# A change to a kernel

A Trainium2 kernel in raw Bass. Each change is traced through the code before it is run; then its result is given, and at the end why.

## The inputs

From the reference program:

~~~python
kernel_name = 'mk_vit_tower_cls_d1_tok_img2048_r4_cd61d4'
~~~

The reference program's inputs, by name, type and shape:

~~~text
x: float32 [16, 256, 64, 2]
cls_tok: float32 [1, 1, 512]
L0_tok_log_dt: float32 [256]
L0_tok_B_ri: float32 [256, 64, 2]
L0_tok_inv_A_real: float32 [256, 64]
L0_tok_A_imag: float32 [256, 64]
L0_attn_gamma: float32 [512]
L0_attn_beta: float32 [512]
L0_attn_W_in: float32 [512, 384]
L0_attn_b_in: float32 [384]
L0_attn_W_out: float32 [128, 512]
L0_attn_b_out: float32 [512]
L0_attn_W_skip: float32 [512, 512]
L0_attn_b_skip: float32 [512]
L0_ffn_gate_w: float32 [512, 8]
L0_ffn_w_gate: float32 [8, 512, 352]
L0_ffn_w_up: float32 [8, 512, 352]
L0_ffn_w_down: float32 [8, 352, 512]
L0_ffn_sw_gate: float32 [512, 704]
L0_ffn_sw_up: float32 [512, 704]
L0_ffn_sw_down: float32 [704, 512]
~~~

## The kernel

This version passes the check below. Parts that the changes do not touch are left out, as marked.

~~~python
import concourse.bass as bass
from concourse import mybir
from contextlib import ExitStack
F32 = mybir.dt.float32
F16 = mybir.dt.float16
I32 = mybir.dt.int32
ALU = mybir.AluOpType
ACT = mybir.ActivationFunctionType
AX = mybir.AxisListType
P = 128
B, T, N, D = 16, 256, 64, 512
S = 128
E, H = 8, 352
HS = 2 * H
EPS = 1e-5
KD = D // P
J = T // 2
NB = 8
NA = D // NB
TC = 16
JC = TC // 2
NCH = T // TC
TOK = B * TC
TILES = 1 + 2 * NCH
SHM = 5
SHT = HS - SHM * P
KH = (H + P - 1) // P
HK = [min(P, H - i * P) for i in range(KH)]
SW, SX, SY = 64.0, 256.0, 4.0
SXW = 1.0 / (SX * SW)
CAP = ((B * T + 1 + P - 1) // P + 1) * P
NSLOT = (2 * (B * T + 1) + E * (P - 1)) // P + 1
NSLOT += NSLOT % 2
ZERO = E * CAP
DUMP = ZERO + P
NR = DUMP + 2 * P
UG = (KD // 2) * 2 * 2 * H
UD = KH * 2 * (D // 2)
UW = UG + UD
NBUF = 4
PER_POOL, PER_DVE = 13, 51
def at_least(eng, sem, value):
    if isinstance(value, int) and value <= 0:
        return
    eng.wait_ge(sem, value)
def apart(eng, sem):
    eng.sem_inc(sem, 1)
class Chain:
    def __init__(self, eng, sem):
        self.eng, self.sem, self.n = eng, sem, 0
        self.loop = None
    def value(self):
        if self.loop is None:
            return self.n
        i, first, start, per = self.loop
        return (i - first) * per + self.n
    def do(self, ins):
        ins.then_inc(self.sem, 1)
        self.n += 1
    def sync(self):
        self.eng.wait_ge(self.sem, self.value())
    def link(self, ins):
        self.do(ins)
        self.sync()
    def enter(self, i, first, per):
        self.loop = (i, first, self.n, per)
    def leave(self, trips):
        i, first, start, per = self.loop
        assert self.n - start == per, ("instructions in the loop", self.n - start)
        self.n = start + per * trips
        self.loop = None
def vit_tower(nc, x, cls_tok, log_dt, b_ri, inv_a_real, a_imag, gamma, beta, w_in, b_in, w_out, b_out,
              w_skip, b_skip, gate_w, w_gate, w_up, w_down, sw_gate, sw_up, sw_down, out):
    top = ExitStack()
    def sem(name):
        return top.enter_context(nc.semaphore(name))
    def sb_in(stack):
        return lambda name, shape, dt: stack.enter_context(nc.sbuf_tensor(name, shape, dt))
    hs_d = nc.dram_tensor("h_tok", [NCH, TOK, D], F32).ap()
    xs_d = nc.dram_tensor("x_slots", [NR, 2 * D], F16).ap()
    ys_d = nc.dram_tensor("y_slots", [NSLOT * P, D], F32).ap()
    rs_d = nc.dram_tensor("resid", [TILES * P, D], F32).ap()
    w16_d = nc.dram_tensor("w_halves", [2 * E, P, UW], F16).ap()
    with top:
        keep = sb_in(top)
        psum = [top.enter_context(nc.psum_tensor(f"bank{i}", [P, D], F32)) for i in range(8)]
# ... lines 87 to 115 left out
        with ExitStack() as ph0:
# ... lines 117 to 149 left out
            def rows(w):
                return w.rearrange("(k p) n -> p k n", p=P)
# ... lines 152 to 184 left out
            def staged(i):
                kind, src, n = jobs[i]
                k = src.shape[1]
                if kind == "d2":
                    return st[i % 2][SHT:2 * SHT, 0:1, 0:n]
                return st[i % 2][:, 0:k, 0:n]
            block = ph0.enter_context(nc.Block())
            @block.sync
            def _(sp):
                sp.dma_start(dtj[:], log_dt.rearrange("(j t) -> j t", t=2)).then_inc(p_in, 16)
                sp.dma_start(aj[:, 0, :], inv_a_real.rearrange("(j t) n -> j (t n)", t=2)).then_inc(p_in, 16)
                sp.dma_start(aj[:, 1, :], a_imag.rearrange("(j t) n -> j (t n)", t=2)).then_inc(p_in, 16)
                sp.dma_start(bj[:], b_ri.rearrange("(j t) n r -> j (t n) r", t=2)).then_inc(p_in, 16)
                sp.dma_start(gam[:], gamma.rearrange("(k p) -> p k", p=P), allow_slow_non_contiguous=True).then_inc(p_in, 16)
                sp.dma_start(bet[:], beta.rearrange("(k p) -> p k", p=P), allow_slow_non_contiguous=True).then_inc(p_in, 16)
                sp.dma_start(bin_[:], b_in.rearrange("(k p) -> p k", p=P), allow_slow_non_contiguous=True).then_inc(p_in, 16)
                sp.dma_start(bo[:, 0, :], b_out.rearrange("(a n) -> a n", a=1)).then_inc(p_in, 16)
                sp.dma_start(bo[:, 1, :], b_skip.rearrange("(a n) -> a n", a=1)).then_inc(p_in, 16)
                sp.dma_start(xj[:].rearrange("j c n r -> j c (n r)"),
                             x.rearrange("c (j t) n r -> j c (t n r)", t=2)).then_inc(p_x, 16)
                for i, (kind, src, n) in enumerate(jobs):
                    at_least(sp, st_lo, i - 1)
                    if i == 2:
                        sp.wait_ge(p_cb, 1)
                    sp.dma_start(staged(i), src).then_inc(st_in[i % 2], 16)
                sp.wait_ge(p_gp, 5)
                sp.dma_start(xs_d[ZERO:ZERO + P, :], zrow[:]).then_inc(p_z, 16)
                sp.wait_ge(p_z, 16)
            @block.gpsimd
            def _(gp):
                nc.gpsimd.memset(ident16[:], 0.0).then_inc(p_gp, 1)
                nc.gpsimd.memset(identf[:], 0.0).then_inc(p_gp, 1)
                nc.gpsimd.memset(tri[:], 1.0).then_inc(p_gp, 1)
                nc.gpsimd.memset(ones16[:], 1.0).then_inc(p_gp, 1)
                nc.gpsimd.memset(zrow[:], 0.0).then_inc(p_gp, 1)
                nc.gpsimd.memset(ones_row[:], 1.0).then_inc(p_gp, 1)
                gp.wait_ge(p_gp, 6)
                for m in (ident16, identf):
                    nc.gpsimd.affine_select(out=m[:], in_=m[:], compare_op=ALU.not_equal, fill=1.0, base=0,
                                            pattern=[[-1, P]], channel_multiplier=1).then_inc(p_gp, 1)
                nc.gpsimd.affine_select(out=tri[:], in_=tri[:], compare_op=ALU.is_gt, fill=0.0, base=0,
                                        pattern=[[1, P]], channel_multiplier=-1).then_inc(p_gp, 1)
                nc.gpsimd.iota(io[:], pattern=[[0, 2], [1, E]], base=0, channel_multiplier=0).then_inc(p_gp, 1)
                nc.gpsimd.iota(pi[:], pattern=[[0, 1]], base=0, channel_multiplier=1).then_inc(p_gp, 1)
            @block.scalar
            def _(act):
                act.wait_ge(p_in, 9 * 16)
                nc.scalar.activation(pw_[:, 0, 0:2], dtj[:], ACT.Exp).then_inc(p_act, 1)
                nc.scalar.activation(pw_[:, 1, :], aj[:, 0, :], ACT.Exp).then_inc(p_act, 1)
                for i, (kind, src, n) in enumerate(jobs):
                    act.wait_ge(st_in[i % 2], 16 * (i // 2 + 1))
                    if kind == "win":
                        act.wait_ge(p_bw, 1)
                    nc.scalar.activation(half(kind, 0), staged(i), ACT.Copy, scale=SW).then_inc(st_hi, 1)
            @block.tensor
            def _(pe):
                pe.wait_ge(p_gp, 8)
                pe.wait_ge(st_in[0], 16)
                pe.wait_ge(p_in, 9 * 16)
                for m in range(3):
                    for k in range(KD):
                        last = nc.tensor.matmul(psum[7][:, m:m + 1], st[0][:, k, m * S:(m + 1) * S],
                                                bet[:, k:k + 1], start=(k == 0), stop=(k == KD - 1))
                last.then_inc(p_cb, 1)
                pe.wait_ge(p_ct, 1)
                for r in range(2):
                    last = nc.tensor.transpose(psum[0][:, r * J:(r + 1) * J], dj[:, r, :], identf[:])
                last.then_inc(p_tp, 1)
                pe.wait_ge(p_ct, 2)
                for g in range(8):
                    r, c0 = g // 4, (g % 4) * 4
                    if g >= 1:
                        at_least(pe, p_te, g)
                    for c in range(4):
                        last = nc.tensor.transpose(psum[1 + g % 2][:, c * J:(c + 1) * J],
                                                   cj[:, r, c0 + c, :], identf[:])
                    last.then_inc(p_tp, 1)
            @block.vector
            def _(v):
                ch = Chain(v, p_v)
                link = ch.link
                TT, TS, STT = nc.vector.tensor_tensor, nc.vector.tensor_scalar, nc.vector.scalar_tensor_tensor
# ... lines 267 to 333 left out
                def cmul(dst, a, b, n):
                    m = lambda i: mtmp[:, i].rearrange("p r (n j) -> p r n j", j=J)[:, :, 0:n, :]
                    for r in range(2):
                        w = b[:, r:r + 1].rearrange("p r (o j) -> p r o j", o=1).broadcast_to([P, 2, n, J])
                        (ch.do if r == 0 else link)(TT(m(r), a, w, ALU.mult))
                    ch.do(TT(dst[:, 0], m(0)[:, 0], m(1)[:, 1], ALU.subtract))
                    link(TT(dst[:, 1], m(0)[:, 1], m(1)[:, 0], ALU.add))
# ... lines 341 to 401 left out
        BX = [psum[0], psum[3]]
        BU = [psum[1], psum[2]]
        BD, BS, BY, BG, BB = psum[3], psum[4], psum[5], psum[6], psum[7]
# ... lines 405 to 457 left out
        LAST = NCH + 1
        clampc = lambda k: k if not isinstance(k, int) else min(k, NCH)
        def iterate(eng, body, chain=None, per=None):
            body(-1)
            for k in range(LOOP0):
                body(k)
            with eng.Fori(LOOP0, LOOP1) as k:
                if chain is not None:
                    chain.enter(k, LOOP0, per)
                body(k)
            if chain is not None:
                chain.leave(LOOP1 - LOOP0)
            for k in range(LOOP1, LAST + 1):
                body(k)
        has = lambda k: not isinstance(k, int) or 0 <= k <= NCH
        htok = lambda k: not isinstance(k, int) or 1 <= k <= NCH
        rows_of = lambda k: (0 if isinstance(k, int) and k == 0 else k * 2 - 1)
        with nc.Block() as block:
            @block.sync
            def _(sp):
                w_g = w_gate.rearrange("e (s k p) n -> (e s) p k n", s=2, p=P)
                w_u = w_up.rearrange("e (s k p) n -> (e s) p k n", s=2, p=P)
                one = lambda ap, u: ap[bass.ds(u, 1)]
                def load_unit(u):
                    for g, w in enumerate((w_g, w_u)):
                        sp.dma_start(rgu[:, g], one(w, u).rearrange("u p k n -> (u p) k n")).then_inc(c_wi, 16)
                    e, c = u // 2, u % 2 * (D // 2)
                    src = w_down[bass.ds(e, 1), :, bass.ds(c, D // 2)].rearrange("e h d -> (e h) d")
                    sp.dma_start(rdn[:, 0:2, :], src[0:2 * P].rearrange("(k p) d -> p k d", p=P)).then_inc(c_wi, 16)
                    sp.dma_start(rdn[0:HK[2], 2, :], src[2 * P:H]).then_inc(c_wi, 16)
                def store_unit(u):
                    dst = one(w16_d, u).rearrange("u p n -> (u p) n")
                    sp.dma_start(dst[:, 0:UG], hgu[:].rearrange("p k h n -> p (k h n)")).then_inc(c_wo, 16)
                    sp.dma_start(dst[:, UG:UW], hdn[:].rearrange("p k h n -> p (k h n)")).then_inc(c_wo, 16)
                def body(k):
                    if htok(k + 1):
                        n = k + 1
                        sp.wait_ge(c_hst, n * NB * 16)
                        at_least(sp, c_prom, n)
                        sp.wait_ge(c_lo2, n)
                        src = hs_d[bass.ds(n - 1, 1)].rearrange("q (i p) d -> p (q i) d", p=P)
                        sp.dma_start(hx[:], src).then_inc(c_hx, 16)
                    elif k + 1 == 0:
                        sp.dma_start(hx[:, 0, :], cls_tok.rearrange("a b d -> (a b) d").broadcast_to([P, D])).then_inc(c_hx, 16)
                    if htok(k - 1):
                        sp.wait_ge(c_wl, k - 1)
                        store_unit(k - 2)
                    if htok(k):
                        load_unit(k - 1)
                    if has(k - 1):
                        n = k - 1
                        sp.wait_ge(c_dev, (n + 1) * 2)
                        r0 = rows_of(n)
                        dst = rs_d[bass.ds(r0 * P, tiles(n) * P)].rearrange("(i p) d -> p i d", p=P)
                        sp.dma_start(dst, r_o[:, 0:tiles(n), :]).then_inc(c_ro, 16)
                    if htok(k + 2):
                        n = k + 2
                        sp.wait_ge(c_toke, n * 2)
                        dst = hs_d[bass.ds(n - 1, 1)].rearrange("q (c t) (b a) -> b (q c) t a", t=TC, a=NA)
                        for b in range(NB):
                            sp.dma_start(dst[b], hst[b * B:(b + 1) * B].rearrange("c j t a -> c (j t) a")).then_inc(c_hst, 16)
                iterate(sp, body)
                sp.wait_ge(c_ro, 16 * (NCH + 1))
                sp.wait_ge(c_wo, 32 * NCH)
            @block.gpsimd
            def _(gp):
                ch = Chain(gp, c_p)
                gp.wait_ge(c_cst, 1)
                def link(ins):
                    ch.link(ins)
                    apart(gp, c_sep)
                TT, TS = nc.gpsimd.tensor_tensor, nc.gpsimd.tensor_scalar
                link(nc.gpsimd.memset(pwc[:, 0, :], -0.5))
                link(nc.gpsimd.memset(pwc[:, 1, :], 0.5))
                def body(k):
                    if has(k + 1):
                        n = k + 1
                        gp.wait_ge(c_st2, n + 1)
                        at_least(gp, c_xf2, n)
                        at_least(gp, c_prom, n)
                        apart(gp, c_sep)
                        link(TS(sc[:, 0, :], mv[:, 0, :, 1], EPS, None, ALU.add))
                        link(TT(sc[:, 1, :], sc[:, 0, :], pwc[:, 0, :], ALU.pow))
                        link(TT(sc[:, 2, :], sc[:, 1, :], sc[:, 1, :], ALU.mult))
                        link(TT(sc[:, 2, :], sc[:, 2, :], mv[:, 0, :, 1], ALU.mult))
                        link(TS(sc[:, 2, :], sc[:, 2, :], EPS, None, ALU.add))
                        link(TT(sc[:, 3, :], sc[:, 2, :], pwc[:, 0, :], ALU.pow))
                        link(TT(sc[:, 4, :], sc[:, 2, :], pwc[:, 1, :], ALU.pow))
                        link(TS(sc[:, 4, :], sc[:, 4, :], SXW, None, ALU.mult))
                        link(TT(sc[:, 3, :], sc[:, 3, :], sc[:, 1, :], ALU.mult))
                        TS(sc[:, 3, :], sc[:, 3, :], SX, None, ALU.mult).then_inc(c_pw2, 1)
                    if has(k - 1):
                        n = k - 1
                        gp.wait_ge(c_sl, n + 1)
                        gp.wait_ge(c_hi3, n * 2 + 2)
                        gp.wait_ge(c_lo3, n * 2 + 2)
                        apart(gp, c_sep)
                        for i in range(tiles(n)):
                            for c in range(2):
                                nc.gpsimd.indirect_dma_start(
                                    out=xs_d, out_offset=bass.IndirectOffsetOnAxis(ap=sl[:, i, c:c + 1], axis=0),
                                    in_=x3r[:, i].rearrange("p h d -> p (h d)"), in_offset=None,
                                ).then_inc(c_sca, 32 // tiles(n))
                    if has(k):
                        n, nt = k, tiles(k)
                        for i in range(nt):
                            gp.wait_ge(c_st3, n * 2 + (i + 1) * 2 // nt)
                            at_least(gp, c_xf3, n * 2)
                            apart(gp, c_sep)
                            link(TS(sc[:, 5, i:i + 1], mv[:, 1, i, 1:2], EPS, None, ALU.add))
                            link(TT(sc[:, 6, i:i + 1], sc[:, 5, i:i + 1], pwc[:, 0, 0:1], ALU.pow))
                            TS(sc[:, 6, i:i + 1], sc[:, 6, i:i + 1], SX, None, ALU.mult).then_inc(c_pw3, 2 // nt)
                    if htok(k):
                        gp.wait_ge(c_wh, k)
                        for g in range(2):
                            TT(hgu[:, :, 1, g * H:(g + 1) * H], rgu[:, g], hgu[:, :, 0, g * H:(g + 1) * H], ALU.subtract)
                        TT(hdn[:, 0:2, 1, :], rdn[:, 0:2, :], hdn[:, 0:2, 0, :], ALU.subtract)
                        TT(hdn[0:HK[2], 2, 1, :], rdn[0:HK[2], 2, :], hdn[0:HK[2], 2, 0, :], ALU.subtract).then_inc(c_wl, 1)
                iterate(gp, body, ch, PER_POOL)
                gp.wait_ge(c_cst, 3)
                for e in range(E):
                    nc.gpsimd.indirect_dma_start(
                        out=xs_d, out_offset=bass.IndirectOffsetOnAxis(ap=zi[:, e:e + 1], axis=0),
                        in_=zrow[:], in_offset=None).then_inc(c_sca, 16)
                gp.wait_ge(c_sca, 64 * (NCH + 1) + 16 * E)
            @block.tensor
            def _(pe):
                MM = nc.tensor.matmul
                def split3(dst, stat_of, mov_of, steps):
                    last = None
                    parts = [(0, 0), (0, 1), (1, 0)]
                    for s_, step in enumerate(steps):
                        for a, b in parts:
                            last = MM(dst, stat_of(step, a), mov_of(step, b),
                                      start=(s_ == 0 and a + b == 0), stop=(s_ == len(steps) - 1 and a == 1))
                    return last
                def transposes(bank, rows):
                    for h in range(2):
                        for c in range(KD):
                            last = nc.tensor.transpose(bank[:].bitcast(F16)[:, (h * KD + c) * P:(h * KD + c + 1) * P],
                                                       rows[:, h, c * P:(c + 1) * P], ident16[:])
                    return last
                def features(k, half):
                    n = k + 2
                    pe.wait_ge(c_tokp, n)
                    if not isinstance(k, int) or k >= 1:
                        pe.wait_ge(c_gm, k * 6)
                    for j in range(4 * half, 4 * half + 4):
                        o = j % 4 * 2 * NA
                        for f in range(2):
                            last = MM(BU[half][:, o:o + 2 * NA], pp[:, f, j].rearrange("p b c -> p (b c)"),
                                      ea[:, f, j].rearrange("p t a -> p (t a)"), start=(f == 0), stop=(f == 1))
                    last.then_inc(c_tokm, 1)
                def rows3(n, i):
                    done = n * 2 + (2 if tiles(n) == 1 else i + 1)
                    pe.wait_ge(c_hi3, done)
                    pe.wait_ge(c_lo3, done)
                    if i == 1 and has(n - 1):
                        pe.wait_ge(c_dev, n * 2)
                    if has(n + 1):
                        pe.wait_ge(c_e2, (n + 2) * 2)
                    transposes(BX[i], x3r[:, i]).then_inc(c_t3, 2 // tiles(n))
                def body(k):
                    if has(k - 1):
# ... lines 622 to 624 left out
                        for m in range(SHM + 1):
# ... lines 626 to 636 left out
                            if m == 3:
                                pe.wait_ge(c_m, n + 1)
                                MM(BS[:, 256:256 + 2 * E], tri[:], m16[:].rearrange("p i e -> p (i e)"), start=True, stop=True)
                                MM(BS[:, 288:288 + 2 * E], ones16[:], m16[:].rearrange("p i e -> p (i e)"),
                                   start=True, stop=True).then_inc(c_rk, 1)
                    def project(i):
# ... lines 643 to 649 left out
                        split3(BS[:], lambda s_, a: x2T[:, a, s_, t], lambda s_, b: wskip[:, s_, b, :], range(KD))
                        MM(BY[:], yT[:, 0, t], wout[:, 0, :], start=True, stop=False)
                        MM(BY[:], yT[:, 0, t], wout[:, 1, :], start=False, stop=False)
                        MM(BY[:], yT[:, 1, t], wout[:, 0, :], start=False, stop=False)
                        MM(BY[:], ones_row[:], brow[:, 0, :], start=False, stop=False)
                        MM(BY[:], ones_row[:], brow[:, 1, :], start=False, stop=True).then_inc(c_out, 2 // tiles(n))
                    def shared_down(i):
                        n = k - 1
                        if i == 0:
                            pe.wait_ge(c_gl, k * 6)
                        at_least(pe, c_dev, n * 2 + i)
                        t = slice(i * P, (i + 1) * P)
                        for m in range(SHM + 1):
                            p0 = 0 if m < SHM else SHT
                            for a, b in ((0, 0), (0, 1), (1, 0)):
                                last = MM(BD[:], gT[p0:P, m, a, t], wsd[p0:P, m, b, :], start=(m == 0 and a + b == 0),
                                          stop=(m == SHM and a == 1))
                        last.then_inc(c_dn, 2 // tiles(n))
# ... lines 668 to 711 left out
            def _(act):
                A = nc.scalar.activation
                def rows_hi(n, i):
                    nt = tiles(n)
                    act.wait_ge(c_xf3, n * 2 + (i + 1) * 2 // nt)
                    if i == 0:
                        at_least(act, c_sca, n * 64)
                    A(x3r[:, i, 0, :], xf[:, i, :], ACT.Copy).then_inc(c_hi3, 2 // nt)
                def tok_out(n, half):
                    act.wait_ge(c_tokm, n * 2 - 1 + half)
                    A(hst[:, half * 4:half * 4 + 4].rearrange("p j t a -> p (j t a)"), BU[half][:], ACT.Copy).then_inc(c_toke, 1)
                def silu(n, m):
                    w = cols(n)
                    act.wait_ge(c_up, n * 6 + m + 1)
                    at_least(act, c_gm, n * 6 + m - 1)
                    p1 = P if m < SHM else SHT
                    A(sgs[P - p1:P, m % 2, 0:w], BU[m % 2][0:p1, 0:w], ACT.Silu, scale=SXW).then_inc(c_sg, 1)
                def ghigh(n, m):
                    w, p0 = cols(n), (0 if m < SHM else SHT)
                    act.wait_ge(c_gm, n * 6 + m + 1)
                    at_least(act, c_dn, n * 2)
                    A(gT[p0:P, m, 0, 0:w], gf[p0:P, m % 2, 0:w], ACT.Copy).then_inc(c_gh, 1)
                def body(k):
# ... lines 735 to 771 left out
                    def rows_t(i):
                        nt = tiles(k)
                        act.wait_ge(c_t3, k * 2 + (i + 1) * 2 // nt)
                        A(x3T[:, :, :, i * P:(i + 1) * P].rearrange("p h k t -> p (h k) t"),
                          BX[i][:].bitcast(F16).rearrange("p (c t) -> p c t", t=P), ACT.Copy).then_inc(c_e3, 2 // nt)
# ... lines 777 to 784 left out
                    if htok(k):
# ... lines 786 to 788 left out
                        A(rdn[:, 0:2, :], rdn[:, 0:2, :], ACT.Copy, scale=SW)
                        A(rdn[0:HK[2], 2, :], rdn[0:HK[2], 2, :], ACT.Copy, scale=SW).then_inc(c_ws, 1)
                    if has(k) and tiles(k) == 2:
                        rows_t(1)
# ... lines 793 to 798 left out
                    if htok(k):
# ... lines 800 to 802 left out
                        A(hdn[:, 0:2, 0, :], rdn[:, 0:2, :], ACT.Copy)
                        A(hdn[0:HK[2], 2, 0, :], rdn[0:HK[2], 2, :], ACT.Copy).then_inc(c_wh, 1)
                act.wait_ge(c_cst, 2)
                iterate(act, body)
            @block.vector
            def _(v):
                ch = Chain(v, c_v)
                link = ch.link
                TT, TS, STT = nc.vector.tensor_tensor, nc.vector.tensor_scalar, nc.vector.scalar_tensor_tensor
                RED = nc.vector.tensor_reduce
                def tok_e(n, part):
                    j = bass.ds((n - 1) * JC, JC)
                    shape = [P, JC, NB, NB]
                    gq = lambda r: pg[:, r, :, j].rearrange("p q (j o) -> p j q o", o=1).broadcast_to(shape)
# ... lines 817 to 830 left out
                def tok_p(n, f):
                    if f < 4:
                        j = bass.ds((n - 1) * JC, JC)
                        shape = [P, JC, NB, B]
                        c_, h_ = ((0, 0), (1, 1), (0, 1), (1, 0))[f]
# ... lines 836 to 850 left out
                def glow(n, m):
                    w, p0 = cols(n), (0 if m < SHM else SHT)
                    v.wait_ge(c_gh, n * 6 + m + 1)
                    TT(gT[p0:P, m, 1, 0:w], gf[p0:P, m % 2, 0:w], gT[p0:P, m, 0, 0:w], ALU.subtract).then_inc(c_gl, 1)
                def gprod(n, m):
                    w, p0 = cols(n), (0 if m < SHM else SHT)
                    v.wait_ge(c_sg, n * 6 + m + 1)
                    at_least(v, c_gl, n * 6 + m - 1)
                    u = BU[m % 2][:, TOK:TOK + w] if m < SHM else BU[m % 2][SHT:P, 0:w]
                    STT(gf[p0:P, m % 2, 0:w], u, SXW, sgs[p0:P, m % 2, 0:w], ALU.mult, ALU.mult).then_inc(c_gm, 1)
                def choose(n):
# ... lines 862 to 867 left out
                    link(TS(f(r(0)), BS[:, 0:nt * E], SXW, None, ALU.mult))
                    ch.do(nc.vector.tensor_copy(logits[:, bass.ds(rows_of(n), nt), :], r(0)))
                    for c in range(2):
                        link(RED(q(c), r(0), AX.X, ALU.max))
# ... lines 872 to 875 left out
                        if c == 0:
                            link(STT(f(r(0)), f(oh[:, 0, 0:nt, :]), -3e38, f(r(0)), ALU.mult, ALU.add))
                    ch.do(nc.vector.tensor_copy(top_l[:, bass.ds(rows_of(n), nt), :],
                                                rm[:, 0:2, 0:nt].rearrange("p c i -> p i c")))
                    if nt == 1:
                        link(TS(oh[:, :, 0, :], oh[:, :, 0, :], mask0[:, 0:1], None, ALU.mult))
                    TT(m16[:, 0:nt, :], oh[:, 0, 0:nt, :], oh[:, 1, 0:nt, :], ALU.add).then_inc(c_m, 1)
                def place(n):
# ... lines 884 to 892 left out
                    both = rm[:, 4:6, 0:nt].rearrange("p c i -> p i c")
                    dst = slots[:, bass.ds(rows_of(n), nt), :]
                    if nt == 1:
                        link(TT(rm[:, 7, :], rm[:, 4:6, 0], dump_s[:], ALU.add))
# ... lines 897 to 920 left out
                def normed(n, i):
                    nt = tiles(n)
                    v.wait_ge(c_pw3, n * 2 + (i + 1) * 2 // nt)
                    if has(n + 1):
                        v.wait_ge(c_lo2, n + 2)
                    TS(xf[:, i, :], h2[:, i, :], mv[:, 1, i, 0:1], sc[:, 6, i:i + 1], ALU.subtract,
                       ALU.mult).then_inc(c_xf3, 2 // nt)
                def rows_lo(n, i):
                    nt = tiles(n)
                    v.wait_ge(c_hi3, n * 2 + (i + 1) * 2 // nt)
                    TT(x3r[:, i, 1, :], xf[:, i, :], x3r[:, i, 0, :], ALU.subtract).then_inc(c_lo3, 2 // nt)
# ... lines 932 to 1016 left out
                link(nc.vector.memset(ea[:].rearrange("p f j t a -> p (f j t a)"), 0.0))
                nc.vector.memset(hdn[HK[2]:P, 2, :, :], 0.0).then_inc(c_cst, 1)
                nc.vector.memset(m16[:], 0.0).then_inc(c_cst, 1)
                v.wait_ge(c_cst, 2)
                for f in range(5):
                    tok_e(1, f)
                iterate(v, body, ch, PER_DVE)
                v.wait_ge(c_sl, NCH + 1)
                TS(zi[:], run[:], pcol[:, 0:1], None, ALU.add).then_inc(c_cst, 1)
        phase1.close()
        wts = keep("wts", [P, TILES, 2], F32)
        tbl = keep("tbl", [P, 3, NSLOT], I32)
        with ExitStack() as ph2:
            t2 = sb_in(ph2)
            wexp = t2("wexp", [P, 2 * E, UW], F16)
            xr = [t2(f"xr{b}", [P, 2, D], F16) for b in range(2)]
            yo = [t2(f"yo{b}", [P, D], F32) for b in range(2)]
            xT = t2("xT", [P, 2, KD, P], F16)
            sg = t2("sg", [P, H], F32)
            gx = t2("gx", [P, H], F32)
            gh = t2("gh", [P, 2, H], F16)
            gT2 = t2("gT2", [P, 2, KH, P], F16)
            io1 = t2("io1", [P, TILES], I32)
            io2 = t2("io2", [P, NSLOT], I32)
            jf = t2("jf", [P, TILES], F32)
            jn = t2("jn", [P, NSLOT], F32)
            cmp1 = t2("cmp1", [P, E, TILES], F32)
            cmp2 = t2("cmp2", [P, NSLOT, E], F32)
            cmp3 = t2("cmp3", [P, NSLOT, E], F32)
            used = t2("used", [P, 3, E], F32)
            jt = t2("jt", [P, 6, NSLOT], F32)
            lx = t2("lx", [P, TILES, E + 1], F32)
            lt = t2("lt", [P, TILES], F32)
            rg = t2("rg", [P, TILES, 2], F32)
            rh = t2("rh", [P, TILES, 2], F32)
            XB, GB, UB, TB, DB = psum[0], psum[1], psum[2], psum[3], psum[4]
            d_w = sem("d_w")
            d_tb = sem("d_tb")
            d_io = sem("d_io")
            d_lx = sem("d_lx")
            d_xl = [sem("d_xl0"), sem("d_xl1")]
            d_ys = [sem("d_ys0"), sem("d_ys1")]
            d_xt = sem("d_xt")
            d_xe = sem("d_xe")
# ... lines 1061 to 1065 left out
            d_gt = sem("d_gt")
            d_ge = sem("d_ge")
            d_dn = sem("d_dn")
            d_ye = sem("d_ye")
            d_sep = sem("d_sep")
            d_v = sem("d_v")
            def over_tiles(eng, body):
                for b in range(2):
                    body(b, b)
                with eng.Fori(1, NSLOT // 2 - 1) as ii:
                    for b in range(2):
                        body(ii * 2 + b, b)
                for b in range(2):
                    body(NSLOT - 2 + b, b)
            at_end = lambda i: isinstance(i, int) and i >= NSLOT
            halfcount = lambda i, b: (i - b) * 8 + 16
            block = ph2.enter_context(nc.Block())
            @block.gpsimd
            def _(gp):
                nc.gpsimd.iota(io1[:], pattern=[[P, TILES]], base=0, channel_multiplier=0).then_inc(d_io, 1)
                nc.gpsimd.iota(io2[:], pattern=[[1, NSLOT]], base=0, channel_multiplier=0).then_inc(d_io, 1)
                for e in range(E):
                    at_least(gp, d_w, 16 * e)
                    gp.dma_start(wexp[:, 2 * e:2 * e + 2, :], w16_d[2 * e:2 * e + 2].rearrange("u p n -> p u n")).then_inc(d_w, 16)
                gp.wait_ge(d_w, 16 * E)
            @block.sync
            def _(sp):
                def load(i, b):
                    row = sp.value_load(tbl[0:1, 1, bass.ds(i, 1)], min_val=0, max_val=NR - P)
                    sp.dma_start(xr[b][:].rearrange("p h d -> p (h d)"), xs_d[bass.ds(row, P), :]).then_inc(d_xl[b], 16)
                def body(i, b):
                    if not at_end(i + 2):
                        sp.wait_ge(d_xt, i + 1)
                        load(i + 2, b)
                    sp.wait_ge(d_ye, i + 1)
                    sp.dma_start(ys_d[bass.ds(i * P, P), :], yo[b][:]).then_inc(d_ys[b], 16)
                sp.wait_ge(d_tb, 1)
                for b in range(2):
                    load(b, b)
                over_tiles(sp, body)
                for b in range(2):
                    sp.wait_ge(d_ys[b], 16 * (NSLOT // 2))
            @block.tensor
            def _(pe):
                MM = nc.tensor.matmul
                X16, T16 = XB[:].bitcast(F16), TB[:].bitcast(F16)
                def rows_T(i, b):
                    pe.wait_ge(d_xl[b], halfcount(i, b))
                    at_least(pe, d_xe, i)
                    for h in range(2):
                        for c in range(KD):
                            last = nc.tensor.transpose(X16[:, (h * KD + c) * P:(h * KD + c + 1) * P],
                                                       xr[b][:, h, c * P:(c + 1) * P], ident16[:])
                    last.then_inc(d_xt, 1)
                def gate_up(i, unit):
                    pe.wait_ge(d_xe, i + 1)
                    at_least(pe, d_gf, i)
                    for c in range(KD):
                        for a, w in ((0, 0), (0, 1), (1, 0)):
                            u, o = bass.ds(unit + c // 2, 1), (c % 2 * 2 + w) * 2 * H
                            s_, e_ = (c == 0 and a + w == 0), (c == KD - 1 and a == 1)
                            MM(GB[:, 0:H], xT[:, a, c, :], wexp[:, u, o:o + H], start=s_, stop=e_)
                            last = MM(UB[:, 0:H], xT[:, a, c, :], wexp[:, u, o + H:o + 2 * H], start=s_, stop=e_)
                    last.then_inc(d_gu, 1)
                def down(i, unit):
                    pe.wait_ge(d_ge, i + 1)
                    at_least(pe, d_ye, i)
                    for c in range(KH):
                        for a, w in ((0, 0), (0, 1), (1, 0)):
                            o = UG + (c * 2 + w) * (D // 2)
                            last = MM(DB[:], gT2[0:HK[c], a, c, :], wexp[0:HK[c], bass.ds(unit, 2), o:o + D // 2],
                                      start=(c == 0 and a + w == 0), stop=(c == KH - 1 and a == 1))
                    last.then_inc(d_dn, 1)
                def prod_T(i):
                    pe.wait_ge(d_gh, i + 1)
                    pe.wait_ge(d_gl, i + 1)
                    at_least(pe, d_ge, i)
                    for h in range(2):
                        for c in range(KH):
                            last = nc.tensor.transpose(T16[0:HK[c], (h * KH + c) * P:(h * KH + c + 1) * P],
                                                       gh[:, h, c * P:c * P + HK[c]], ident16[:])
                    last.then_inc(d_gt, 1)
                def unit_of(i):
                    apart(pe, d_sep)
                    return pe.value_load(tbl[0:1, 0, bass.ds(i, 1)], min_val=0, max_val=2 * (E - 1))
                def body(i, b):
                    apart(pe, d_sep)
                    count = pe.value_load(tbl[0:1, 2, bass.ds(i, 1)], min_val=16, max_val=16 * E)
                    pe.wait_ge(d_w, count)
                    gate_up(i, unit_of(i))
                    if not at_end(i + 1):
                        rows_T(i + 1, 1 - b)
                    if not isinstance(i, int) or i > 0:
                        down(i - 1, unit_of(i - 1))
                    prod_T(i)
                pe.wait_ge(d_tb, 1)
                rows_T(0, 0)
                over_tiles(pe, body)
                down(NSLOT - 1, unit_of(NSLOT - 1))
            @block.scalar
            def _(act):
                A = nc.scalar.activation
                def rows_out(i):
                    act.wait_ge(d_xt, i + 1)
                    at_least(act, d_gu, i)
                    A(xT[:].rearrange("p h k t -> p (h k t)"), XB[:].bitcast(F16), ACT.Copy).then_inc(d_xe, 1)
                def body(i, b):
                    act.wait_ge(d_gu, i + 1)
                    A(sg[:], GB[:, 0:H], ACT.Silu, scale=SXW).then_inc(d_sg, 1)
                    act.wait_ge(d_gf, i + 1)
                    at_least(act, d_gt, i)
                    A(gh[:, 0, :], gx[:], ACT.Copy).then_inc(d_gh, 1)
                    if not at_end(i + 1):
                        rows_out(i + 1)
                act.wait_ge(d_lx, 1)
                A(lx[:], lx[:], ACT.Exp).then_inc(d_lx, 1)
                rows_out(0)
                over_tiles(act, body)
            @block.vector
            def _(v):
                ch = Chain(v, d_v)
                link = ch.link
                TT, TS, STT = nc.vector.tensor_tensor, nc.vector.tensor_scalar, nc.vector.scalar_tensor_tensor
                RED = nc.vector.tensor_reduce
                v.wait_ge(d_io, 2)
                ch.do(nc.vector.tensor_copy(jf[:], io1[:]))
                link(nc.vector.tensor_copy(jn[:], io2[:]))
                link(TS(used[:, 0, :], rev[:, 0, :], float(CAP), -float(CAP * E), ALU.mult, ALU.add))
                link(TT(used[:, 0, :], run[:], used[:, 0, :], ALU.add))
                e_by = lambda ap, n: ap.rearrange("p (e o) -> p e o", o=1).broadcast_to([P, E, n])
                link(TT(cmp1[:], e_by(used[:, 0, :], TILES), jf[:].rearrange("p (o j) -> p o j", o=1).broadcast_to([P, E, TILES]),
                        ALU.is_gt))
                link(RED(used[:, 1, :], cmp1[:], AX.X, ALU.add))
                link(nc.vector.memset(used[:, 0, :], 1.0))
                link(nc.vector.tensor_tensor_scan(used[:, 2, :], used[:, 0, :], used[:, 1, :], 0.0, ALU.mult, ALU.add))
                by_j = lambda ap: ap.rearrange("p (o e) -> p o e", o=1).broadcast_to([P, NSLOT, E])
                link(TT(cmp2[:], jn[:].rearrange("p (j o) -> p j o", o=1).broadcast_to([P, NSLOT, E]), by_j(used[:, 2, :]), ALU.is_ge))
                link(RED(jt[:, 0, :], cmp2[:], AX.X, ALU.add))
                link(TT(cmp3[:], cmp2[:], by_j(used[:, 1, :]), ALU.mult))
# ... lines 1205 to 1215 left out
                link(TS(used[:, 0, :], used[:, 1, :], float(P), -float(CAP), ALU.mult, ALU.add))
                link(nc.vector.tensor_copy(rg[:], slots[:]))
                for e in range(E - 1):
                    link(TS(rh[:], slots[:], float((e + 1) * CAP), used[:, 0, e:e + 1], ALU.is_ge, ALU.mult))
                    link(TT(rg[:], rg[:], rh[:], ALU.add))
                link(nc.vector.tensor_copy(rows_y[:, 0:TILES, :], rg[:]))
                wide = lambda ap: ap.broadcast_to([P, TILES, E])
                link(TT(lx[:, :, 0:E], logits[:], wide(top_l[:, :, 0:1]), ALU.subtract))
                TT(lx[:, :, E], top_l[:, :, 1], top_l[:, :, 0], ALU.subtract).then_inc(d_lx, 1)
                v.wait_ge(d_lx, 2)
                link(RED(lt[:], lx[:, :, 0:E], AX.X, ALU.add))
                link(nc.vector.reciprocal(wts[:, :, 0], lt[:]))
                link(TT(wts[:, :, 1], wts[:, :, 0], lx[:, :, E], ALU.mult))
                def out_of(i, b):
                    v.wait_ge(d_dn, i + 1)
                    at_least(v, d_ys[b], halfcount(i, b) - 16)
                    TS(yo[b][:], DB[:], 1.0 / SW, None, ALU.mult).then_inc(d_ye, 1)
                def body(i, b):
                    v.wait_ge(d_sg, i + 1)
                    at_least(v, d_gl, i)
                    STT(gx[:], UB[:, 0:H], SXW, sg[:], ALU.mult, ALU.mult).then_inc(d_gf, 1)
                    v.wait_ge(d_gh, i + 1)
                    TT(gh[:, 1, :], gx[:], gh[:, 0, :], ALU.subtract).then_inc(d_gl, 1)
                    if not isinstance(i, int) or i > 0:
                        out_of(i - 1, 1 - b)
                    v.wait_ge(d_gt, i + 1)
                    T16 = TB[:].bitcast(F16)
                    tt = lambda c0, c1: T16[:, 0:2 * KH * P].rearrange("p (h c t) -> p h c t", h=2, c=KH)[:, :, c0:c1, :]
                    nc.vector.tensor_copy(gT2[:, :, 0:KH - 1, :], tt(0, KH - 1))
                    nc.vector.tensor_copy(gT2[0:HK[-1], :, KH - 1:KH, :], tt(KH - 1, KH)[0:HK[-1]]).then_inc(d_ge, 1)
                over_tiles(v, body)
                out_of(NSLOT - 1, 1)
        with ExitStack() as ph3:
            t3 = sb_in(ph3)
            idx = t3("idx", [P, NBUF, 2], I32)
            rr = t3("rr", [P, NBUF, D], F32)
            y1 = t3("y1", [P, NBUF, 2, D], F32)
            e_r = [sem(f"e_r{b}") for b in range(NBUF)]
            e_y = [sem(f"e_y{b}") for b in range(NBUF)]
            e_o = [sem(f"e_o{b}") for b in range(NBUF)]
            e_f = sem("e_f")
            e_i = [sem(f"e_i{b}") for b in range(NBUF)]
            e_sep = sem("e_sep")
            e_m = sem("e_m")
            block = ph3.enter_context(nc.Block())
            assert (TILES - 1) % NBUF == 0
            GR = (TILES - 1) // NBUF
            def before(g, b):
                return g + (1 if b == 0 else 0)
            def run_groups(eng, body):
                body(0, 0, 0, 0)
                for b in range(NBUF):
                    body(b + 1, before(0, b), b, 0)
                with eng.Fori(1, GR) as g:
                    for b in range(NBUF):
                        body(g * NBUF + (b + 1), before(g, b), b, g)
            @block.sync
            def _(sp):
                def body(tile, n, b, g):
                    at_least(sp, e_o[b], n * 16)
                    sp.dma_start(rr[:, b, :], rs_d[bass.ds(tile * P, P), :]).then_inc(e_r[b], 16)
                run_groups(sp, body)
            @block.gpsimd
            def _(gp):
                def body(tile, n, b, g):
                    at_least(gp, e_o[b], n * 16)
                    gp.wait_ge(e_i[b], n + 1)
                    apart(gp, e_sep)
                    for c in range(2):
                        nc.gpsimd.indirect_dma_start(out=y1[:, b, c, :], out_offset=None, in_=ys_d,
                                                     in_offset=bass.IndirectOffsetOnAxis(ap=idx[:, b, c:c + 1], axis=0)).then_inc(e_y[b], 16)
                run_groups(gp, body)
            @block.vector
            def _(v):
                STT = nc.vector.scalar_tensor_tensor
                def body(tile, n, b, g):
                    v.wait_ge(e_r[b], n * 16 + 16)
                    v.wait_ge(e_y[b], n * 32 + 32)
                    after = 1 if isinstance(tile, int) and tile == 0 else tile + NBUF
                    nc.vector.tensor_copy(idx[:, b:b + 1, :], rows_y[:, bass.ds(after, 1), :]).then_inc(e_i[b], 1)
                    wv = lambda c: wts[:, bass.ds(tile, 1), c]
                    STT(rr[:, b, :], y1[:, b, 0, :], wv(0), rr[:, b, :], ALU.mult, ALU.add).then_inc(e_m, 1)
                    v.wait_ge(e_m, tile + 1)
                    STT(rr[:, b, :], y1[:, b, 1, :], wv(1), rr[:, b, :], ALU.mult, ALU.add).then_inc(e_f, 1)
                nc.vector.tensor_copy(idx[:, 0, :], rows_y[:, 0, :]).then_inc(e_i[0], 1)
                for b in range(1, NBUF):
                    nc.vector.tensor_copy(idx[:, b, :], rows_y[:, 1 + b, :]).then_inc(e_i[b], 1)
                run_groups(v, body)
            @block.scalar
            def _(act):
                def body(tile, n, b, g):
                    act.wait_ge(e_f, tile + 1)
                    if isinstance(tile, int) and tile == 0:
                        act.dma_start(out[:, 0:1, :].rearrange("(o c) t d -> o c (t d)", o=1),
                                      rr[0:1, b, :].rearrange("p (o d) -> p o d", o=1).broadcast_to([1, B, D])).then_inc(e_o[b], 16)
                        return
                    c0 = (b % 2) * (B // 2)
                    t0_ = g * (2 * TC) + (1 + (b // 2) * TC)
                    act.dma_start(out[c0:c0 + B // 2, bass.ds(t0_, TC), :], rr[:, b, :]).then_inc(e_o[b], 16)
                run_groups(act, body)
                for b in range(NBUF):
                    act.wait_ge(e_o[b], 16 * (GR + (b == 0)))
_INS = ["x", "cls_tok", "L0_tok_log_dt", "L0_tok_B_ri", "L0_tok_inv_A_real", "L0_tok_A_imag", "L0_attn_gamma", "L0_attn_beta",
        "L0_attn_W_in", "L0_attn_b_in", "L0_attn_W_out", "L0_attn_b_out", "L0_attn_W_skip", "L0_attn_b_skip", "L0_ffn_gate_w",
        "L0_ffn_w_gate", "L0_ffn_w_up", "L0_ffn_w_down", "L0_ffn_sw_gate", "L0_ffn_sw_up", "L0_ffn_sw_down"]
def kernel(**inputs):
# ... lines 1322 to 1327 left out
    for name in _INS:
        a = _np.ascontiguousarray(inputs[name])
        arrays["in_" + name] = a
        args.append(nc.dram_tensor("in_" + name, a.shape, _mybir.dt.from_np(a.dtype), kind="ExternalInput").ap())
    out = nc.dram_tensor("out", (B, T + 1, D), F32, kind="ExternalOutput").ap()
# ... lines 1333 to 1336 left out
~~~

## The check

Each version is built for the chip and then run in the instruction-level simulator with its race detector on. The run must end, and the outputs must be finite and agree with the reference within bounds. A version can fail by a data race, a semaphore race, a deadlock, NaN or inf, wrong values, a read of memory that it has not written, or a refusal by the build. The simulator fills memory that was never written with NaN and refuses most reads of bytes that still belong to an earlier tile.

## Change 1, to the kernel above

~~~diff
--- before.py
+++ after.py
@@ -1035,7 +1035,7 @@
             sg = t2("sg", [P, H], F32)
             gx = t2("gx", [P, H], F32)
             gh = t2("gh", [P, 2, H], F16)
-            gT2 = t2("gT2", [P, 2, KH, P], F16)
+            gT2 = [t2(f"gT2{b}", [P, 2, KH, P], F16) for b in range(2)]
             io1 = t2("io1", [P, TILES], I32)
             io2 = t2("io2", [P, NSLOT], I32)
             jf = t2("jf", [P, TILES], F32)
@@ -1127,13 +1127,13 @@
                             MM(GB[:, 0:H], xT[:, a, c, :], wexp[:, u, o:o + H], start=s_, stop=e_)
                             last = MM(UB[:, 0:H], xT[:, a, c, :], wexp[:, u, o + H:o + 2 * H], start=s_, stop=e_)
                     last.then_inc(d_gu, 1)
-                def down(i, unit):
+                def down(i, b, unit):
                     pe.wait_ge(d_ge, i + 1)
                     at_least(pe, d_ye, i)
                     for c in range(KH):
                         for a, w in ((0, 0), (0, 1), (1, 0)):
                             o = UG + (c * 2 + w) * (D // 2)
-                            last = MM(DB[:], gT2[0:HK[c], a, c, :], wexp[0:HK[c], bass.ds(unit, 2), o:o + D // 2],
+                            last = MM(DB[:], gT2[b][0:HK[c], a, c, :], wexp[0:HK[c], bass.ds(unit, 2), o:o + D // 2],
                                       start=(c == 0 and a + w == 0), stop=(c == KH - 1 and a == 1))
                     last.then_inc(d_dn, 1)
                 def prod_T(i):
@@ -1153,15 +1153,18 @@
                     count = pe.value_load(tbl[0:1, 2, bass.ds(i, 1)], min_val=16, max_val=16 * E)
                     pe.wait_ge(d_w, count)
                     gate_up(i, unit_of(i))
+                    if not isinstance(i, int) or i > 0:
+                        prod_T(i - 1)
                     if not at_end(i + 1):
                         rows_T(i + 1, 1 - b)
-                    if not isinstance(i, int) or i > 0:
-                        down(i - 1, unit_of(i - 1))
-                    prod_T(i)
+                    if not isinstance(i, int) or i > 1:
+                        down(i - 2, b, unit_of(i - 2))
                 pe.wait_ge(d_tb, 1)
                 rows_T(0, 0)
                 over_tiles(pe, body)
-                down(NSLOT - 1, unit_of(NSLOT - 1))
+                prod_T(NSLOT - 1)
+                for b in range(2):
+                    down(NSLOT - 2 + b, b, unit_of(NSLOT - 2 + b))
             @block.scalar
             def _(act):
                 A = nc.scalar.activation
@@ -1172,11 +1175,11 @@
                 def body(i, b):
                     act.wait_ge(d_gu, i + 1)
                     A(sg[:], GB[:, 0:H], ACT.Silu, scale=SXW).then_inc(d_sg, 1)
+                    if not at_end(i + 1):
+                        rows_out(i + 1)
                     act.wait_ge(d_gf, i + 1)
                     at_least(act, d_gt, i)
                     A(gh[:, 0, :], gx[:], ACT.Copy).then_inc(d_gh, 1)
-                    if not at_end(i + 1):
-                        rows_out(i + 1)
                 act.wait_ge(d_lx, 1)
                 A(lx[:], lx[:], ACT.Exp).then_inc(d_lx, 1)
                 rows_out(0)
@@ -1234,17 +1237,23 @@
                     v.wait_ge(d_sg, i + 1)
                     at_least(v, d_gl, i)
                     STT(gx[:], UB[:, 0:H], SXW, sg[:], ALU.mult, ALU.mult).then_inc(d_gf, 1)
+                    if not isinstance(i, int) or i > 0:
+                        prod_out(i - 1, 1 - b)
                     v.wait_ge(d_gh, i + 1)
                     TT(gh[:, 1, :], gx[:], gh[:, 0, :], ALU.subtract).then_inc(d_gl, 1)
-                    if not isinstance(i, int) or i > 0:
-                        out_of(i - 1, 1 - b)
+                    if not isinstance(i, int) or i > 1:
+                        out_of(i - 2, b)
+                def prod_out(i, b):
                     v.wait_ge(d_gt, i + 1)
+                    at_least(v, d_dn, i - 1)
                     T16 = TB[:].bitcast(F16)
                     tt = lambda c0, c1: T16[:, 0:2 * KH * P].rearrange("p (h c t) -> p h c t", h=2, c=KH)[:, :, c0:c1, :]
-                    nc.vector.tensor_copy(gT2[:, :, 0:KH - 1, :], tt(0, KH - 1))
-                    nc.vector.tensor_copy(gT2[0:HK[-1], :, KH - 1:KH, :], tt(KH - 1, KH)[0:HK[-1]]).then_inc(d_ge, 1)
+                    nc.vector.tensor_copy(gT2[b][:, :, 0:KH - 1, :], tt(0, KH - 1))
+                    nc.vector.tensor_copy(gT2[b][0:HK[-1], :, KH - 1:KH, :], tt(KH - 1, KH)[0:HK[-1]]).then_inc(d_ge, 1)
                 over_tiles(v, body)
-                out_of(NSLOT - 1, 1)
+                prod_out(NSLOT - 1, 1)
+                for b in range(2):
+                    out_of(NSLOT - 2 + b, b)
         with ExitStack() as ph3:
             t3 = sb_in(ph3)
             idx = t3("idx", [P, NBUF, 2], I32)
~~~

### Trace

1. Hunks in order.
- `gT2` becomes a list of two SBUF tensors, each `[P, 2, KH, P]` F16.
- `down(i, b, unit)` reads `gT2[b]`; its waits on `d_ge` and `d_ye` are unchanged.
- PE `body`: `prod_T(i - 1)` comes right after `gate_up(i)`, then `rows_T(i + 1)`, then `down(i - 2, b, ...)`. The tail gains `prod_T(NSLOT - 1)` and two `down` calls. Banks TB, XB and DB; semaphores `d_gt`, `d_xt`, `d_dn`.
- ACT `body`: `rows_out(i + 1)` moves ahead of the `gh[:, 0]` copy. Touches XB, `xT`, `d_xe`.
- DVE `body`: `prod_out(i - 1, 1 - b)` follows the `gx` write, and `out_of` lags two tiles. `prod_out` gains `at_least(v, d_dn, i - 1)`. The tail gains `prod_out(NSLOT - 1, 1)` and two `out_of` calls.
- The SP and Pool streams of this phase are not altered.

2. Names and space. Is `prod_out` bound before use? `body` names it in its closure, and `over_tiles(v, body)` runs after the `def`, so it is bound. Growth is 2·3·128·2 = 1536 bytes per partition. The `keep` tensors are partly left out, so no total can be formed, but the growth is small. The operands keep their shape, engine and memory.

3. Parity of `gT2`. In `body(i, b)`, b = i mod 2. `prod_out(i - 1, 1 - b)` writes the slot of tile i-1, and `down(i - 2, b)` reads the slot of tile i-2. NSLOT = 9210 // 128 + 1 = 72, even, so tail tiles 70 and 71 use slots 0 and 1. Is slot reuse guarded? `prod_out(j)` waits `d_dn >= j - 1`, so `down(j - 2)`, the last reader of that slot, has completed. Written before read: `down(j)` waits `d_ge >= j + 1`. Closed by those two waits.

4. TB and `gh`. `prod_T(j)` waits `d_ge >= j`, so the copies out of TB for tile j-1 are finished. The ACT write of `gh[:, 0]` for tile i waits `d_gt >= i`, after the transposes of i-1. The DVE write of `gh[:, 1]` follows `d_gh >= i + 1`, which carries that same order. No race.

5. XB, `xT`, `sg` and `gx` with the earlier `rows_out`. `rows_out(i + 1)` waits `d_xt >= i + 2` and `d_gu >= i + 1`, so `gate_up(i)` no longer reads `xT`. `rows_T(i + 1)` waits `d_xe >= i + 1` before it overwrites XB. `sg` is rewritten after `gate_up(i)`, which waited `d_gf >= i`, so the DVE reader is done. `gx` is rewritten after `d_gl >= i` and after the DVE's earlier wait on `d_gh`. All ordered.

6. DB and `yo`. `down(j)` waits `d_ye >= j`, so `out_of(j - 1)` has read DB. `out_of(j)` waits `d_dn >= j + 1`, and its `d_ys` wait guards `yo[b]`. For j = 2, `halfcount(2, 0) - 16` = 16, the store of tile 0. Ordered.

7. Hand run of the compute engines, taking loads as given for now.
- i = 0: `rows_T(0)`, `rows_out(0)` (`d_xe` 1), `gate_up(0)` (`d_gu` 1), `rows_T(1)` (`d_xt` 2). ACT does Silu and `rows_out(1)` (`d_xe` 2). DVE writes `gx` (`d_gf` 1), ACT raises `d_gh` to 1, DVE raises `d_gl` to 1. No `down`.
- i = 1: `gate_up(1)` (`d_gu` 2), `prod_T(0)` (`d_gt` 1), `rows_T(2)` (`d_xt` 3). The guard `i > 1` is false, so still no `down`. DVE does `prod_out(0, 0)` (`d_ge` 1) and no `out_of`.
- i = 2 (first `Fori` trip): `gate_up(2)`, `prod_T(1)`, `rows_T(3)`, and only then `down(0)`.

8. Are the loads really available? The SP stream takes part through `d_ye`, so it has to be followed too. SP first issues `load(0)` and `load(1)`, then runs
`sp.wait_ge(d_xt, i + 1)`, `load(i + 2, b)`, `sp.wait_ge(d_ye, i + 1)`, store.
Its waits stand in one instruction stream, so a later `load` is not issued while an earlier wait blocks.
- SP `body(0)`: `d_xt >= 1` is met, `load(2)` is issued, then it waits `d_ye >= 1`.
- SP `body(1)`: only after that come `d_xt >= 2` and `load(3, 1)`.
So `load(3)` depends on `d_ye >= 1`, the first increment of which is in `out_of(0)`.

9. Who supplies `d_ye` = 1? `out_of(0, 0)` is called in DVE `body(2)` and waits `d_dn >= 1`. `d_dn` is raised only by `down`, and the first, `down(0)`, stands in PE `body(2)` after `rows_T(3, 1)`. That `rows_T` begins `pe.wait_ge(d_xl[b], halfcount(i, b))`; for tile 3, b = 1 this is (3 - 1)·8 + 16 = 32. `d_xl[1]` gets 16 from `load(1)` and reaches 32 only with `load(3)`.

The ring: PE at `rows_T(3)` needs `load(3)`; SP needs `d_ye >= 1` before `load(3)`; DVE needs `d_dn >= 1` before `out_of(0)`; PE issues `down(0)` only past `rows_T(3)`. Each wait stalls its own stream, so no reordering frees it.

10. Does the guard skip `rows_T(3)`? `at_end(i + 1)` is false for a register value, so it runs. Did the old order avoid this? It placed `down(i - 1)` in PE `body(i)`, so `down(0)` was issued in `body(1)`, before `rows_T(3)` in `body(2)`, and `out_of(0)` ran in DVE `body(1)`. The extra tile of lag consumes the slack that SP's `d_ye` wait left.

11. Do the other engines get that far? ACT in `body(2)` completes Silu and then stops in `rows_out(3)` on `d_xt >= 4`. DVE in `body(2)` writes `gx`, does `prod_out(1, 1)` with `d_gt` = 2 (its `d_dn` bound is 0), and stops at `d_gh >= 3`, which ACT cannot give. DVE therefore does not even reach `out_of(0)`; everything is stuck behind PE.

12. Weighing. Buffer ordering up to tile 2 is covered by the waits in steps 3 to 6, so no race is expected earlier. The ring of step 9 is independent of timing and holds on every schedule. The middle tiles, tail and phase 3 are never reached. The forecast is a hang in the expert phase at tile 2, with PE waiting on `d_xl[1] >= 32` and SP on `d_ye >= 1`.

Verdict before the run: it deadlocks (chance of passing: 3 in 100).

### Result

The version deadlocked.

~~~text
DeadlockException: Deadlock detected!
simulate(): machine quiescent with 6 timeline(s) still parked — deadlock:
  Core 0: ACT waits for PE, PE waits for SP, SP waits for DVE, DVE waits for ACT.
  The program has branches, so an instruction said to be still to come may never run.
  Core 0: ACT is stuck at I-6480 (EventSemaphore, just before kernel.py:1174): d_xt (Sem173) is 3 and must be >= 4. PE I-5571 (Matmult, kernel.py:1117) would add 1, but comes 8 instructions after I-5563, where PE is stuck; 2 more instructions would add to it.
  Core 0: PE is stuck at I-5563 (EventSemaphore, just before kernel.py:1117): d_xl1 (Sem170) is 16 and must be >= 32. SP I-4974 (DMACopy, kernel.py:1095) would add 16, but comes 5 instructions after I-4959, where SP is stuck; 1 more instruction would add to it.
  Core 0: SP is stuck at I-4959 (DMACopy, kernel.py:1101): d_ye (Sem183) is 0 and must be >= 1. DVE I-6637 (TensorScalarPtr, kernel.py:1235) would add 1, but comes 3 instructions after I-6630, where DVE is stuck; 5 more instructions would add to it.
  Core 0: DVE is stuck at I-6630 (TensorTensor, kernel.py:1243): d_gh (Sem178) is 2 and must be >= 3. ACT I-6484 (Activation, kernel.py:1182) would add 1, but comes 3 instructions after I-6480, where ACT is stuck; 3 more instructions would add to it.
  Core 0: PL is stuck at I-6702 (EventSemaphore, just after kernel.py:1089): barrier_Pool_Activation_PE_DVE_SP_gather (Sem96) is 0 and must be >= 4. ACT I-6693 (Drain, just before kernel.py:1318) would add 1, but comes 21 instructions after I-6480, where ACT is stuck; 7 more instructions would add to it.
~~~

## Why change 1 failed

Another version passed the same check. Against the failing version:

~~~diff
--- before.py
+++ after.py
@@ -1093,16 +1093,21 @@
                 def load(i, b):
                     row = sp.value_load(tbl[0:1, 1, bass.ds(i, 1)], min_val=0, max_val=NR - P)
                     sp.dma_start(xr[b][:].rearrange("p h d -> p (h d)"), xs_d[bass.ds(row, P), :]).then_inc(d_xl[b], 16)
+                def store(i, b):
+                    sp.wait_ge(d_ye, i + 1)
+                    sp.dma_start(ys_d[bass.ds(i * P, P), :], yo[b][:]).then_inc(d_ys[b], 16)
                 def body(i, b):
                     if not at_end(i + 2):
                         sp.wait_ge(d_xt, i + 1)
                         load(i + 2, b)
-                    sp.wait_ge(d_ye, i + 1)
-                    sp.dma_start(ys_d[bass.ds(i * P, P), :], yo[b][:]).then_inc(d_ys[b], 16)
+                    if not isinstance(i, int) or i > 1:
+                        store(i - 2, b)
                 sp.wait_ge(d_tb, 1)
                 for b in range(2):
                     load(b, b)
                 over_tiles(sp, body)
+                for b in range(2):
+                    store(NSLOT - 2 + b, b)
                 for b in range(2):
                     sp.wait_ge(d_ys[b], 16 * (NSLOT // 2))
             @block.tensor
~~~

SP could not issue tile 3's load before tile 0 was finished, while PE now needed that load before finishing tile 0. In SP `body(0)`, `sp.wait_ge(d_ye, i + 1)` blocks on `d_ye >= 1`; the later `body(1)` holds `load(3, 1)`, which would take `d_xl1` from 16 to 32.

PE I-5563 waits for that 32 in `rows_T(3)`, ahead of `down(0)` in `body(2)`. So `d_xt` stays 3 and ACT stops in `rows_out(3)` at `d_xt >= 4`, before its third `gh[:, 0]` copy. DVE then stops at `d_gh >= 3`, ahead of `out_of(0)`, which alone raises `d_ye` to 1. PL waits only at the block's closing barrier.

The repair's `store(i - 2, b)` delays SP's `d_ye` wait by two tiles, so `load(3)` follows only `d_xt >= 2`; the two tail `store` calls write tiles 70 and 71. That cures the cycle.

The deciding rule comes from the code: each engine's waits stand in its own program order, and these form a cycle. The Trainium skill's hang-debugging page names an unsatisfiable set of semaphore waits as a cause of hangs, so a chip would hang too (not run there).

The trace in hindsight. The forecast was right. Steps 8 and 9 decided it by following SP, whose lines the change left alone, and recounting `halfcount(3, 1)` as (3 - 1)·8 + 16 = 32. The message confirms `d_xl1` 16 against 32 and `d_ye` 0 against 1. Step 9 closed the ring through `d_dn`; the printed ring goes through `d_gh` and `d_xt`, which step 11 traced exactly, with DVE stopped at `d_gh >= 3` and ACT at `d_xt >= 4`. Both rings hold. The buffer orders of steps 3 to 6 gain support from the passing version, which leaves those lines alone. In the original kernel PE issued `down(0)` in `body(1)`, before `rows_T(3)`, as step 10 states.

To carry over. When a change delays a stage of a software pipeline by a tile on some engines, walk the unchanged DMA-issuing engine too: check that no wait on the delayed stage's semaphore stands ahead of a load which that stage now needs.
